# A change to a kernel

A Trainium2 kernel in raw Bass. Each change is traced through the code before it is run; then its result is given, and at the end why.

## The inputs

From the reference program:

~~~python
kernel_name = 'mk_seq_postln_d1_jaxref_r8_1ee1c7'
~~~

The reference program's inputs, by name, type and shape:

~~~text
L0_attn_x: float32 [16, 256, 128]
L0_attn_Wq: float32 [128, 128]
L0_attn_Wk: float32 [128, 128]
L0_attn_Wv: float32 [128, 128]
L0_attn_Wo: float32 [128, 128]
L0_attn_bo: float32 [128]
L0_ffn_ln1_g: float32 [128]
L0_ffn_ln1_b: float32 [128]
L0_ffn_ln2_g: float32 [128]
L0_ffn_ln2_b: float32 [128]
L0_ffn_wq: float32 [128, 128]
L0_ffn_bq: float32 [128]
L0_ffn_wk: float32 [128, 128]
L0_ffn_bk: float32 [128]
L0_ffn_wv: float32 [128, 128]
L0_ffn_bv: float32 [128]
L0_ffn_wo: float32 [128, 128]
L0_ffn_bo: float32 [128]
L0_ffn_gate_w: float32 [128, 8]
L0_ffn_gate_b: float32 [8]
L0_ffn_w1: float32 [8, 128, 512]
L0_ffn_b1: float32 [8, 512]
L0_ffn_w2: float32 [8, 512, 128]
L0_ffn_b2: float32 [8, 128]
~~~

## The kernel

This version passes the check below. Parts that the changes do not touch are left out, as marked.

~~~python
from contextlib import ExitStack
import concourse.bass as bass
from concourse import mybir
F32 = mybir.dt.float32
BF16 = mybir.dt.bfloat16
U32 = mybir.dt.uint32
I32 = mybir.dt.int32
ALU = mybir.AluOpType
ACT = mybir.ActivationFunctionType
AX = mybir.AxisListType
P = 128
B, S, D = 16, 256, 128
H, HD = 16, 8
HH = H // 2
BLK = S // P
JOBS = 2 * B
E, F = 8, 512
FC = F // P
TOK = B * S
# ... lines 20 to 23 left out
UNITS = (6, 8)
LATE_O = (5, 4)
EPS = 1e-5
SCALE = HD ** -0.5
# ... lines 28 to 36 stand in the diff
    return 0 if job < B else 1
def unit_base(job, layer):
    return job * (2 * UNITS[0]) if layer == 0 else job * (2 * UNITS[1]) - B * 2 * (UNITS[1] - UNITS[0])
def run_slots(eng, slot):
# ... lines 41 to 47 left out
    with eng.Fori(10, 14) as i:
        for par in range(2):
# ... lines 50 to 63 stand in the diff
    if not isinstance(value, int):
        eng.sem_inc(HOLDS[eng.engine], 1)
def is_job(k):
    return 0 <= k < JOBS
def seq_postln_kernel(nc, x, Wq, Wk, Wv, Wo, bo, ln1_g, ln1_b, ln2_g, ln2_b, wq, bq, wk, bk, wv, bv,
                      wo, bo1, gate_w, gate_b, w1, b1, w2, b2, out):
    with ExitStack() as ctx:
        def sb(name, shape, dt=F32):
            return ctx.enter_context(nc.sbuf_tensor(name, shape, dt))
        def psum(name, shape):
            return ctx.enter_context(nc.psum_tensor(name, shape, F32))
        def sem(name):
# ... lines 76 to 82 stand in the diff
        causal_b = sb("causal_b", [P, P], BF16)
# ... lines 84 to 90 stand in the diff
        bqk = sb("bqk", [P, 2])
        ln1 = sb("ln1", [P, 2])
        bv_all = sb("bv_all", [P, D])
        bo_all = sb("bo_all", [P, 2, D])
        ln2_all = sb("ln2_all", [P, 2, D])
# ... lines 96 to 102 stand in the diff
        b1_in = sb("b1_in", [E * FC, P])
        xin = sb("xin", [P, 2, BLK, D])
        xres = sb("xres", [P, 2, BLK, D])
        xhat = sb("xhat", [P, BLK, D])
# ... lines 107 to 116 left out
        probs = sb("probs", [P, 2, UNITS[1], 512])
# ... lines 118 to 136 left out
        hnT = sb("hnT", [P, S])
        logits = sb("logits", [P, BLK, E])
        top = sb("top", [P, BLK])
# ... lines 140 to 158 stand in the diff
        tT = sb("tT", [P, 3, D])
        wt = sb("wt", [P, 3, W_COLS])
        midT = sb("midT", [P, 3, F])
        resid = sb("resid", [P, 3, D])
        z = sb("z", [P, 3, D])
# ... lines 164 to 170 stand in the diff
        ps_exp = [psum(f"ps_exp{b}", [P, 512]) for b in range(2)]
        ps_acc = [psum(f"ps_acc{b}", [P, 512]) for b in range(2)]
        ps_mv = psum("ps_mv", [P, 512])
        ps_x = psum("ps_x", [P, 512])
        first_in = sem("first_in")
        consts_in = sem("consts_in")
        experts_in = sem("experts_in")
        biases_in = sem("biases_in")
# ... lines 179 to 184 left out
        rows_out = [sem(f"rows_out{p}") for p in range(2)]
        pads_out = sem("pads_out")
        trow_in = [sem(f"trow_in{p}") for p in range(6)]
        out_out = [sem(f"out_out{p}") for p in range(3)]
        consts_ready = sem("consts_ready")
        zeros_ready = sem("zeros_ready")
        b1_turned = sem("b1_turned")
        biases_ready = sem("biases_ready")
        max_scored = sem("max_scored")
        max_reduced = sem("max_reduced")
        exp_scored = sem("exp_scored")
        exp_done = sem("exp_done")
# ... lines 197 to 201 left out
        m_rows_ready = sem("m_rows_ready")
# ... lines 203 to 210 left out
        v_ready = sem("v_ready")
# ... lines 212 to 240 left out
        rank_step = sem("rank_step")
        base_moved = sem("base_moved")
        slots_ready = sem("slots_ready")
        plan_step = sem("plan_step")
        base_ready = sem("base_ready")
        plan_ready = sem("plan_ready")
        t_turned = sem("t_turned")
        tT_ready = sem("tT_ready")
        wt_ready = sem("wt_ready")
        resid_ready = sem("resid_ready")
        mid_scored = sem("mid_scored")
        midT_ready = sem("midT_ready")
        y_scored = sem("y_scored")
# ... lines 254 to 275 stand in the diff
                k, g, p = n + d, i + (par + d) // 2, (par + d) % 2
# ... lines 277 to 348 left out
            def slot(i, par, n):
# ... lines 350 to 355 left out
                if is_job(n + 2):
# ... lines 357 to 369 stand in the diff
                k, p = n + 1, (par + 1) % 2
                l = layer_of(k)
                r = 2 * p + hf
                done = unit_base(2 * i + par + 1, l) + hf * UNITS[l] + u
                bank = ps_max[u % 2]
                if u == 0:
                    pe.wait_ge(ops_in[r], 16 * LOAD_DMAS * (i + (par + 1) // 2 + 1))
                if not (k == 0 and hf == 0 and u < 2):
                    pe.wait_ge(max_reduced, done - 1)
# ... lines 379 to 389 left out
                else:
# ... lines 391 to 394 left out
                    last = nc.tensor.matmul(bank[:].rearrange("p (a s) -> p a s", a=4), ident_b[:],
                                            causal_b[:].unsqueeze(1).to_broadcast([P, 4, P]), start=False, stop=True,
                                            skip_group_check=True)
                last.then_inc(max_scored, 1)
            def exp_unit(i, par, n, hf, u):
# ... lines 400 to 410 stand in the diff
                    a, kb, w0, nw, q0 = u // 3, 0, 2 * (u % 3), 2, 0
# ... lines 412 to 419 left out
                last.then_inc(exp_scored, 1)
# ... lines 421 to 517 left out
            def gate(i, par, n):
# ... lines 519 to 522 left out
                last.then_inc(gated, 1)
            def rank(i, par, n):
# ... lines 525 to 527 left out
                nc.tensor.matmul(ps_x[:, 0:BLK * E], below_b[:], onehot_b[:].rearrange("p b e -> p (b e)"),
                                 start=True, stop=False, skip_group_check=True)
                nc.tensor.matmul(ps_x[:, E:BLK * E], ones_b[:], onehot_b[:, 0], start=False, stop=True, skip_group_check=True)
                for blk in range(BLK):
# ... lines 532 to 537 stand in the diff
                units = max(UNITS[layer_of(k)] for k in (n, n + 1) if is_job(k)) if is_job(n) or is_job(n + 1) else 8
                for u in range(units):
# ... lines 540 to 575 left out
                    if u == 6 and hf == 0 and is_job(n - 2) and layer_of(n - 2) == 1:
# ... lines 577 to 629 stand in the diff
                l = layer_of(n)
                job = 2 * i + par
                done = unit_base(job, l) + hf * UNITS[l] + u
# ... lines 633 to 639 stand in the diff
                              w2[e].rearrange("(c p) h -> p c h", p=P)).then_inc(experts_in, 16)
            def copy_max(i, par, n, d, hf):
# ... lines 642 to 645 left out
                nc.scalar.activation(m_rows[:, hf], ps_mv[0:TERMS * HH * BLK, 0:P],
                                     ACT.Copy).then_inc(m_rows_ready, 1)
# ... lines 648 to 674 left out
            def copy_acc(i, par, n, d, hf):
# ... lines 676 to 680 left out
                nc.scalar.activation(oT[:, hf], ps_acc[hf][:, 0:S], ACT.Copy).then_inc(acc_copied, 1)
            def copy_ooT(i, par, n):
# ... lines 683 to 685 left out
                nc.scalar.activation(ooT[:], ps_acc[1][:, 0:S], ACT.Copy).then_inc(ooT_ready, 1)
            def copy_hnT(i, par, n):
                act.wait_ge(hn_turned, 2 * i + par - 1 - B)
# ... lines 689 to 694 stand in the diff
                        exp_unit(i, par, n, hf, u)
# ... lines 696 to 713 left out
                    if u == 5 and hf == 1 and is_job(n + 3):
# ... lines 715 to 759 stand in the diff
                k = n + 1
                l = layer_of(k)
                job = 2 * i + par + 1
                done = unit_base(job, l) + hf * UNITS[l] + u
                dve.wait_ge(max_scored, done + 1)
# ... lines 765 to 874 left out
            def route(i, par, n, step):
# ... lines 876 to 894 left out
                if step < 4:
                    ins.then_inc(route_step, 1)
                else:
                    if n - 3 >= B:
                        dve.wait_ge(rank_step, RANK_STEPS * job)
                    nc.vector.tensor_tensor(onehot_b[:], rev[:].unsqueeze(1).to_broadcast([P, BLK, E]),
                                            first[:].unsqueeze(2).to_broadcast([P, BLK, E]), ALU.is_equal).then_inc(onehot_ready, 1)
# ... lines 902 to 923 stand in the diff
            dve.wait_ge(zeros_ready, 1)
            for a in range(2):
                ins = nc.vector.memset(v_aug[:, :, :, a:H:2, 16 * a + HD:16 * a + HD + 1].rearrange("p j b h c -> p (j b) h c"), 1.0)
            ins.then_inc(zeros_ready, 1)
            def step(i, par, n, hf):
                routed = is_job(n - 2) and layer_of(n - 2) == 1
                for u in range(8):
# ... lines 931 to 947 left out
                    else:
# ... lines 949 to 960 left out
                        if u == 6 and is_job(n + 3):
# ... lines 962 to 967 stand in the diff
                    dve.wait_ge(consts_ready, CONST_STEPS)
                step(i, par, n, 0)
                step(i, par, n, 1)
# ... lines 971 to 1050 stand in the diff
                done = unit_base(2 * i + par, 0) + hf * UNITS[0] + u
                hold(pool, exp_done, done + 1)
# ... lines 1053 to 1108 left out
            def make_rows(i, par, n):
# ... lines 1110 to 1123 left out
                nc.gpsimd.tensor_tensor(yg[:], yn_rows[:], ln2_all[:, 0].unsqueeze(1).to_broadcast([P, BLK, D]),
                                        ALU.mult).then_inc(y_gained, 1)
                hold(pool, y_gained, job + 1)
                nc.gpsimd.tensor_tensor(rows[:, p, :, 0:D], yg[:], ln2_all[:, 1].unsqueeze(1).to_broadcast([P, BLK, D]),
                                        ALU.add).then_inc(rows_ready, 1)
            def scatter_rows(i, par, n):
                p = (par - 3) % 2
# ... lines 1131 to 1138 stand in the diff
                n_const[0] += 1
                hold(pool, consts_ready, n_const[0])
            made(nc.gpsimd.memset(ones_b[:], 1.0))
# ... lines 1142 to 1144 left out
            made(nc.gpsimd.affine_select(out=below_b[:], in_=ones_b[:], compare_op=ALU.is_gt, fill=0.0, base=0,
                                         pattern=[[1, P]], channel_multiplier=-1))
            made(nc.gpsimd.tensor_scalar(causal_b[:], below_b[:], MASKED, None, ALU.mult))
            made(nc.gpsimd.memset(zero_rows[:].bitcast(U32), 0))
# ... lines 1149 to 1160 stand in the diff
            nc.gpsimd.dma_start(b1_in[:], b1.rearrange("e (c f) -> (e c) f", f=P)).then_inc(biases_in, 16)
            nc.gpsimd.dma_start(b2_all[:], b2.partition_broadcast(P)).then_inc(biases_in, 16)
# ... lines 1163 to 1165 left out
            def step(i, par, n, hf):
                for u in range(8):
# ... lines 1168 to 1182 left out
                    if u == 4 and hf == 0 and is_job(n + 3) and layer_of(n + 3) == 1:
# ... lines 1184 to 1189 stand in the diff
                step(i, par, n, 0)
# ... lines 1191 to 1236 stand in the diff
_FEATURE_MAJOR = ('L0_attn_Wq', 'L0_attn_Wk', 'L0_ffn_wq', 'L0_ffn_bq', 'L0_ffn_wk', 'L0_ffn_bk')
# ... lines 1238 to 1259 left out
~~~

## The check

Each version is built for the chip and then run in the instruction-level simulator with its race detector on. The run must end, and the outputs must be finite and agree with the reference within bounds. A version can fail by a data race, a semaphore race, a deadlock, NaN or inf, wrong values, a read of memory that it has not written, or a refusal by the build. The simulator fills memory that was never written with NaN and refuses most reads of bytes that still belong to an earlier tile. The race detector takes semaphore waits and drains, with what follows from them, as order. Queue order serves between TensorE's matmuls and transposes, except in the row-tile case below; on another engine it does not order a compute instruction's write after an earlier compute instruction's read, whatever the distance. It also counts as data races, when nothing orders them, two engines on one PSUM bank and 32-partition quadrant, reads included; two matmuls from different row tiles of one tiling mode into one bank and quadrant; and two Pool instructions in which different Q7 cores both read or both write the same 16 partitions, the cores being counted from each operand's start partition. A wait on an engine's compute instruction covers its earlier compute instructions. Most reads of SBUF or PSUM bytes last written under another tensor's name are refused, padding included.

## Change 1, to the kernel above

~~~diff
--- before.py
+++ after.py
@@ -28,9 +28,11 @@
 MASKED = -3.0e38
 ROW = 2 * D + 4
 TOKEN_AT = 2 * D
-REGION = TOK + P
+JOBS_OF = (11, B - 11)
+REGION = tuple(n * S + P for n in JOBS_OF)
 W_COLS = F + FC + D
-TILES = TOK // P + E - 1
+TILES_OF = tuple(n * S // P + E - 1 for n in JOBS_OF)
+TILES = sum(TILES_OF)
 ONE_ONE = 0x3F803F80
 NOWHERE = 1 << 20
 def layer_of(job):
@@ -50,14 +52,21 @@
             slot(i, par, 20 + par)
     for n in range(28, 34):
         slot(n // 2, n % 2, n)
+TILE_UNITS = {(31, 0): (3, 4, 5, 6, 7), (31, 1): range(8), (32, 0): (0, 2, 3, 4, 5, 6), (32, 1): (0, 1, 2, 4),
+              (33, 0): (4, 5, 6, 7), (33, 1): (0, 1)}
+TILE_STEPS = {at: t - 2 for t, at in enumerate((n, hf, u) for (n, hf), units in TILE_UNITS.items() for u in units)}
+assert len(TILE_STEPS) == TILES_OF[0]
 def run_tiles(eng, first, end, step):
-    for t in range(first, 6):
+    loops = (TILES - 2 - 30) // 6
+    for t in range(first, 30):
         step(0, t)
-    with eng.Fori(0, 5) as i:
-        for t in range(6, 12):
+    with eng.Fori(0, loops) as i:
+        for t in range(30, 36):
             step(i, t)
-    for t in range(36, end):
+    for t in range(30 + 6 * loops, end):
         step(0, t)
+def phase_of(job):
+    return 0 if job < JOBS_OF[0] else 1
 HOLDS = {}
 def hold(eng, sem, value):
     eng.wait_ge(sem, value)
@@ -76,7 +85,7 @@
             return ctx.enter_context(nc.semaphore(name))
         parts_dram = nc.dram_tensor("parts_dram", [2, 2 * TERMS, HD, H, S], BF16).ap()
         x1_dram = nc.dram_tensor("x1_dram", [B, S, D], F32).ap()
-        rows_dram = nc.dram_tensor("rows_dram", [E * REGION + P, ROW], F32).ap()
+        rows_dram = [nc.dram_tensor(f"rows_dram{ph}", [E * REGION[ph] + P, ROW], F32).ap() for ph in range(2)]
         out_rows = out.rearrange("b s d -> (b s) d")
         ident = sb("ident", [P, P])
         ident_b = sb("ident_b", [P, P], BF16)
@@ -84,7 +93,6 @@
         below_b = sb("below_b", [P, P], BF16)
         ones_b = sb("ones_b", [P, P], BF16)
         zero_rows = sb("zero_rows", [TERMS, HH * S], BF16)
-        eps = sb("eps", [P, 1])
         minus_half = sb("minus_half", [P, BLK])
         w_in = sb("w_in", [P, 2, 3, D])
         w_out = sb("w_out", [P, 2, D])
@@ -96,7 +104,7 @@
         gate_w_sb = sb("gate_w_sb", [P, E])
         gate_b_all = sb("gate_b_all", [P, E])
         rev = sb("rev", [P, E])
-        region_at = sb("region_at", [P, E])
+        region_at = sb("region_at", [P, 2, E])
         w1_all = sb("w1_all", [P, E * W_COLS])
         w2_sb = sb("w2_sb", [P, E * FC * D])
         b2_all = sb("b2_all", [P, E, D])
@@ -140,19 +148,19 @@
         is_top = sb("is_top", [P, BLK, E])
         first = sb("first", [P, BLK])
         onehot_b = sb("onehot_b", [P, BLK, E], BF16)
-        base = sb("base", [P, E])
+        base = sb("base", [P, 2, E])
         at = sb("at", [P, BLK, E])
         slot_u = sb("slot_u", [P, 2, BLK], U32)
         pad_rows = sb("pad_rows", [P, ROW])
-        base_i = sb("base_i", [P, E], I32)
+        base_i = sb("base_i", [P, 2, E], I32)
         count_i = sb("count_i", [P, E], I32)
         passed_rows = sb("passed_rows", [P, E])
         ends = sb("ends", [P, 4, E])
-        tile_no = sb("tile_no", [P, TILES, E])
-        past = sb("past", [P, TILES, E])
+        tile_no = sb("tile_no", [P, TILES_OF[0], E])
+        past = sb("past", [P, TILES_OF[0], E])
         tile_e = sb("tile_e", [P, TILES])
         tile_row = sb("tile_row", [P, TILES])
-        row_terms = sb("row_terms", [P, TILES, E])
+        row_terms = sb("row_terms", [P, TILES_OF[0], E])
         tile_e_i = sb("tile_e_i", [P, TILES], I32)
         tile_row_i = sb("tile_row_i", [P, TILES], I32)
         trow = sb("trow", [P, 6, ROW])
@@ -164,7 +172,7 @@
         zst = sb("zst", [P, 3, 6])
         zmv = sb("zmv", [P, 3, 2])
         tokens = sb("tokens", [P, 6, 1], U32)
-        zsd = sb("zsd", [P, 3])
+        zve = sb("zve", [P, 3])
         zrstd = sb("zrstd", [P, 3])
         zout = sb("zout", [P, 3, D])
         ps_max = [psum(f"ps_max{b}", [P, 512]) for b in range(2)]
@@ -254,22 +262,25 @@
         z_ready = sem("z_ready")
         z_stats = sem("z_stats")
         z_moments = sem("z_moments")
-        z_sd = sem("z_sd")
+        z_var = sem("z_var")
         z_rstd = sem("z_rstd")
         z_out = sem("z_out")
         for e in (nc.vector, nc.gpsimd, nc.sync):
             HOLDS[e.engine] = sem(f"holds{len(HOLDS) % 3}")
         ROUTE_STEPS = 3
+        PLAN_STEPS = 10
         RANK_STEPS = 2
         N_CONSTS = 6 + 2 + 2 + 3 + 2 + 2
         CONST_STEPS = 19
         IDENT_STEPS = 3
         block = ctx.enter_context(nc.Block())
-        def pad_regions(eng, experts):
-            eng.wait_ge(base_ready, 1)
+        def exp_bank(n, u):
+            return ps_exp[u % 2 if n < JOBS - 1 else 0]
+        def pad_regions(eng, ph, experts):
+            eng.wait_ge(base_ready, ph + 1)
             for e in experts:
-                at_row = eng.value_load(base_i[0:1, e:e + 1], min_val=0, max_val=E * REGION)
-                eng.dma_start(rows_dram[bass.ds(at_row, P)], pad_rows[:]).then_inc(pads_out, 16)
+                at_row = eng.value_load(base_i[0:1, ph, e:e + 1], min_val=0, max_val=E * REGION[ph])
+                eng.dma_start(rows_dram[ph][bass.ds(at_row, P)], pad_rows[:]).then_inc(pads_out, 16)
         @block.sync
         def _(sp):
             def load_input(i, par, n, d):
@@ -357,13 +368,41 @@
                     store_parts(i, par, n, 2)
                 if is_job(n):
                     load_max(i, par, n, 0, 1)
+                if n == JOBS - 2:
+                    pad_regions(sp, 0, range(0, E, 2))
+                    pad_behind(0)
                 if is_job(n + 2):
                     load_ops(i, par, n, 2, 0)
                 if is_job(n + 1):
                     load_max(i, par, n, 1, 0)
                 if is_job(n - 1) and layer_of(n - 1) == 0:
                     store_x1(i, par, n)
+                if n == JOBS - 2:
+                    rows_complete(0)
+                    for t in range(3):
+                        load_t(0, t)
+            def load_t(i, t):
+                ph = 0 if t < TILES_OF[0] else 1
+                at_row = sp.value_load(tile_row_i[0:1, bass.ds(6 * i + t, 1)], min_val=0, max_val=E * REGION[ph])
+                if t >= 6:
+                    hold(sp, t_turned, 6 * i + t - 5)
+                    hold(sp, resid_ready, 6 * i + t - 5)
+                sp.dma_start(trow[:, t % 6], rows_dram[ph][bass.ds(at_row, P)]).then_inc(trow_in[t % 6], 16)
+            def rows_complete(ph):
+                sp.wait_ge(plan_ready, ph + 1)
+                for p in range(2):
+                    jobs = (sum(JOBS_OF[:ph + 1]) + 1 - p) // 2
+                    sp.wait_ge(rows_out[p], 32 * jobs)
+                sp.wait_ge(pads_out, 16 * (E + 1) * (ph + 1))
+            def pad_behind(ph):
+                sp.dma_start(rows_dram[ph][E * REGION[ph]:E * REGION[ph] + P], pad_rows[:]).then_inc(pads_out, 16)
             run_slots(sp, slot)
+            for t in range(3, TILES_OF[0]):
+                load_t(0, t)
+            pad_regions(sp, 1, range(0, E, 2))
+            pad_behind(1)
+            rows_complete(1)
+            run_tiles(sp, TILES_OF[0], TILES, load_t)
         @block.tensor
         def _(pe):
             def max_unit(i, par, n, hf, u):
@@ -400,11 +439,11 @@
                 l = layer_of(n)
                 r = 2 * par + hf
                 done = unit_base(2 * i + par, l) + hf * UNITS[l] + u
-                bank = ps_exp[u % 2]
+                bank = exp_bank(n, u)
                 if u == 0:
                     pe.wait_ge(m_in[r], 16 * (i + 1))
                 if not (n == 0 and hf == 0 and u < 2):
-                    pe.wait_ge(exp_done, done - 1)
+                    pe.wait_ge(exp_done, done - 1 if n < JOBS - 1 else done)
                 if l == 1:
                     a, kb, w0, nw, q0 = u // 4, u // 2 % 2, 2 * (u % 2), 2, 0
                 elif u % 3 < 2:
@@ -532,6 +571,47 @@
                     last = nc.tensor.matmul(ps_x[:, BLK * E:(BLK + 1) * E], ones_b[:], onehot_b[:, blk],
                                             start=(blk == 0), stop=(blk == BLK - 1), skip_group_check=True)
                 last.then_inc(ranked, 1)
+            def turn_t(i, t):
+                pe.wait_ge(trow_in[t % 6], 16 * (i + t // 6 + 1))
+                if t >= 1:
+                    pe.wait_ge(tT_ready, 6 * i + t)
+                nc.tensor.transpose(ps_mv[:, 0:P], trow[:, t % 6, 0:D], ident[:]).then_inc(t_turned, 1)
+            def mid_t(i, t):
+                bank = ps_max[t % 2]
+                pe.wait_ge(tT_ready, 6 * i + t + 1)
+                pe.wait_ge(wt_ready, 6 * i + t + 1)
+                if t >= 2:
+                    pe.wait_ge(midT_ready, 6 * i + t - 1)
+                for c in range(FC):
+                    last = nc.tensor.matmul(bank[:, c * P:(c + 1) * P], wt[:, t % 3, c * P:(c + 1) * P], tT[:, t % 3],
+                                            start=True, stop=True, skip_group_check=True)
+                last.then_inc(mid_scored, 1)
+            def y_t(i, t, number):
+                to = ps_exp[1][:, 0:D]
+                e = pe.value_load(tile_e_i[0:1, bass.ds(number, 1)], min_val=0, max_val=E - 1)
+                pe.wait_ge(midT_ready, 6 * i + t + 1)
+                if t >= 1:
+                    pe.wait_ge(z_ready, 6 * i + t)
+                for c in range(FC):
+                    last = nc.tensor.matmul(to, midT[:, t % 3, c * P:(c + 1) * P],
+                                            w2_sb[:, bass.ds(e * F + c * D, D)], start=(c == 0), stop=(c == FC - 1),
+                                            skip_group_check=True)
+                last.then_inc(y_scored, 1)
+            def expert_step(i, t):
+                if t == -2:
+                    pe.wait_ge(experts_in, 16 * 2 * E)
+                    pe.wait_ge(max_reduced, unit_base(JOBS, 1))
+                    pe.wait_ge(m_rows_ready, 2 * JOBS)
+                    pe.wait_ge(v_ready, JOBS)
+                    pe.wait_ge(exp_done, unit_base(JOBS - 1, 1))
+                if t in (0, TILES_OF[0]):
+                    pe.wait_ge(plan_ready, 1 + t // TILES_OF[0])
+                if t + 2 < TILES:
+                    turn_t(i, t + 2)
+                if 0 <= t + 1 < TILES:
+                    mid_t(i, t + 1)
+                if 0 <= t:
+                    y_t(i, t, 6 * i + t)
             pe.wait_ge(consts_ready, IDENT_STEPS)
             pe.wait_ge(first_in, 32)
             def step(i, par, n, hf):
@@ -577,53 +657,20 @@
                         gate(i, par, n)
                     if u == 7 and hf == 1 and is_job(n - 2) and layer_of(n - 2) == 1:
                         rank(i, par, n)
+                    if (n, hf, u) in TILE_STEPS:
+                        expert_step(0, TILE_STEPS[n, hf, u])
             def slot(i, par, n):
                 if n == -1:
                     pe.wait_ge(consts_in, 16 * N_CONSTS)
                     pe.wait_ge(consts_ready, CONST_STEPS)
+                    pe.wait_ge(biases_in, 16 * 2)
+                    nc.tensor.transpose(ps_acc[0][:, 0:E * FC], b1_in[:], ident[0:E * FC, 0:E * FC]).then_inc(b1_turned, 1)
+                if n == 0:
+                    pe.wait_ge(biases_ready, 1)
                 step(i, par, n, 0)
                 step(i, par, n, 1)
             run_slots(pe, slot)
-            pe.wait_ge(biases_in, 16 * 2)
-            pe.wait_ge(slots_ready, B)
-            nc.tensor.transpose(ps_x[:, 0:E * FC], b1_in[:], ident[0:E * FC, 0:E * FC]).then_inc(b1_turned, 1)
-            pe.wait_ge(biases_ready, 1)
-            pe.wait_ge(plan_ready, 1)
-            pe.wait_ge(experts_in, 16 * 2 * E)
-            def turn_t(i, t):
-                pe.wait_ge(trow_in[t % 6], 16 * (i + t // 6 + 1))
-                if t >= 2:
-                    pe.wait_ge(tT_ready, 6 * i + t - 1)
-                nc.tensor.transpose((ps_x, ps_exp[1])[t % 2][:, 0:P], trow[:, t % 6, 0:D], ident[:]).then_inc(t_turned, 1)
-            def mid_t(i, t):
-                bank = (ps_max[0], ps_max[1], ps_exp[0])[t % 3]
-                pe.wait_ge(tT_ready, 6 * i + t + 1)
-                pe.wait_ge(wt_ready, 6 * i + t + 1)
-                if t >= 3:
-                    pe.wait_ge(midT_ready, 6 * i + t - 2)
-                for c in range(FC):
-                    last = nc.tensor.matmul(bank[:, c * P:(c + 1) * P], wt[:, t % 3, c * P:(c + 1) * P], tT[:, t % 3],
-                                            start=True, stop=True, skip_group_check=True)
-                last.then_inc(mid_scored, 1)
-            def y_t(i, t, number):
-                bank = (ps_mv, ps_acc[0], ps_acc[1])[t % 3]
-                e = pe.value_load(tile_e_i[0:1, bass.ds(number, 1)], min_val=0, max_val=E - 1)
-                pe.wait_ge(midT_ready, 6 * i + t + 1)
-                if t >= 3:
-                    pe.wait_ge(z_ready, 6 * i + t - 2)
-                for c in range(FC):
-                    last = nc.tensor.matmul(bank[:, 0:D], midT[:, t % 3, c * P:(c + 1) * P],
-                                            w2_sb[:, bass.ds(e * F + c * D, D)], start=(c == 0), stop=(c == FC - 1),
-                                            skip_group_check=True)
-                last.then_inc(y_scored, 1)
-            def expert_step(i, t):
-                if t + 2 < TILES:
-                    turn_t(i, t + 2)
-                if 0 <= t + 1 < TILES:
-                    mid_t(i, t + 1)
-                if 0 <= t:
-                    y_t(i, t, 6 * i + t)
-            run_tiles(pe, -2, TILES, expert_step)
+            run_tiles(pe, TILES_OF[0] - 2, TILES, expert_step)
         @block.scalar
         def _(act):
             def exp_unit(i, par, n, hf, u):
@@ -633,7 +680,7 @@
                 act.wait_ge(exp_scored, done + 1)
                 if u == 0 and n >= 1:
                     act.wait_ge(pv_done, 2 * job - 2 + hf + 1)
-                nc.scalar.activation(probs[:, hf, u], ps_exp[u % 2][:], ACT.Exp, scale=SCALE).then_inc(exp_done, 1)
+                nc.scalar.activation(probs[:, hf, u], exp_bank(n, u)[:], ACT.Exp, scale=SCALE).then_inc(exp_done, 1)
             def load_expert(e):
                 act.dma_start(w1_all[:, e * W_COLS:e * W_COLS + F], w1[e]).then_inc(experts_in, 16)
                 act.dma_start(w2_sb[:, e * F:(e + 1) * F].rearrange("p (c h) -> p c h", c=FC),
@@ -689,6 +736,25 @@
                 if n - 3 >= B:
                     act.wait_ge(gated, 2 * i + par - 2 - B)
                 nc.scalar.activation(hnT[:], ps_x[:, 0:S], ACT.Copy).then_inc(hnT_ready, 1)
+            def relu_mid(i, t):
+                bank = ps_max[t % 2]
+                act.wait_ge(mid_scored, 6 * i + t + 1)
+                if t >= 3:
+                    act.wait_ge(y_scored, 6 * i + t - 2)
+                for c in range(FC):
+                    ins = nc.scalar.activation(midT[:, t % 3, c * P:(c + 1) * P], bank[:, c * P:(c + 1) * P], ACT.Relu,
+                                               bias=wt[:, t % 3, F + c:F + c + 1])
+                ins.then_inc(midT_ready, 1)
+            def copy_tT(i, t):
+                act.wait_ge(t_turned, 6 * i + t + 1)
+                if t >= 3:
+                    act.wait_ge(mid_scored, 6 * i + t - 2)
+                nc.scalar.activation(tT[:, t % 3], ps_mv[:, 0:P], ACT.Copy).then_inc(tT_ready, 1)
+            def expert_step(i, t):
+                if 0 <= t < TILES:
+                    relu_mid(i, t)
+                if t + 2 < TILES:
+                    copy_tT(i, t + 2)
             def step(i, par, n, hf):
                 for u in range(8):
                     if is_job(n) and u < UNITS[layer_of(n)]:
@@ -715,45 +781,24 @@
                         first_qk(i, par, n)
                     if u == 6 and hf == 1 and is_job(n + 3):
                         second_qk(i, par, n)
+                    if (n, hf, u) == (JOBS - 2, 0, 6):
+                        pad_regions(act, 0, range(1, E, 2))
+                    if (n, hf, u) in TILE_STEPS:
+                        expert_step(0, TILE_STEPS[n, hf, u])
             def slot(i, par, n):
+                if n == -1:
+                    by_expert = w1_all[:].rearrange("p (e w) -> p e w", e=E)
+                    act.wait_ge(b1_turned, 1)
+                    nc.scalar.activation(by_expert[:, :, F:F + FC], ps_acc[0][:, 0:E * FC].rearrange("p (e c) -> p e c", e=E),
+                                         ACT.Copy)
+                    nc.scalar.activation(by_expert[:, :, F + FC:W_COLS], b2_all[:], ACT.Copy).then_inc(biases_ready, 1)
                 if n == 0:
                     act.wait_ge(consts_in, 16 * N_CONSTS)
                 step(i, par, n, 0)
                 step(i, par, n, 1)
             run_slots(act, slot)
-            pad_regions(act, range(1, E, 2))
-            by_expert = w1_all[:].rearrange("p (e w) -> p e w", e=E)
-            act.wait_ge(b1_turned, 1)
-            nc.scalar.activation(by_expert[:, :, F:F + FC], ps_x[:, 0:E * FC].rearrange("p (e c) -> p e c", e=E), ACT.Copy)
-            nc.scalar.activation(by_expert[:, :, F + FC:W_COLS], b2_all[:], ACT.Copy).then_inc(biases_ready, 1)
-            def relu_mid(i, t):
-                bank = (ps_max[0], ps_max[1], ps_exp[0])[t % 3]
-                act.wait_ge(mid_scored, 6 * i + t + 1)
-                if t >= 3:
-                    act.wait_ge(y_scored, 6 * i + t - 2)
-                for c in range(FC):
-                    ins = nc.scalar.activation(midT[:, t % 3, c * P:(c + 1) * P], bank[:, c * P:(c + 1) * P], ACT.Relu,
-                                               bias=wt[:, t % 3, F + c:F + c + 1])
-                ins.then_inc(midT_ready, 1)
-            def copy_tT(i, t):
-                act.wait_ge(t_turned, 6 * i + t + 1)
-                if t >= 3:
-                    act.wait_ge(mid_scored, 6 * i + t - 2)
-                nc.scalar.activation(tT[:, t % 3], (ps_x, ps_exp[1])[t % 2][:, 0:P], ACT.Copy).then_inc(tT_ready, 1)
-            def deviation_t(i, t):
-                r = t % 3
-                act.wait_ge(z_moments, 6 * i + t + 1)
-                if t >= 3:
-                    act.wait_ge(z_rstd, 6 * i + t - 2)
-                nc.scalar.activation(zsd[:, r:r + 1], zmv[:, r, 1:2], ACT.Sqrt, bias=eps[:]).then_inc(z_sd, 1)
-            def expert_step(i, t):
-                if 0 <= t < TILES:
-                    relu_mid(i, t)
-                if t + 2 < TILES:
-                    copy_tT(i, t + 2)
-                if 0 <= t - 1:
-                    deviation_t(i, t - 1)
-            run_tiles(act, -2, TILES + 1, expert_step)
+            pad_regions(act, 1, range(1, E, 2))
+            run_tiles(act, TILES_OF[0] - 2, TILES, expert_step)
         @block.vector
         def _(dve):
             def reduce_unit(i, par, n, hf, u):
@@ -902,22 +947,129 @@
             def place(i, par, n, step):
                 job = 2 * i + par - 3 - B
                 p = (par - 3) % 2
+                ph = phase_of(n - 3 - B)
                 if step == 0:
                     dve.wait_ge(ranked, job + 1)
                     if n - 4 >= B:
                         dve.wait_ge(base_moved, job)
                     nc.vector.tensor_tensor(at[:], ps_x[:, 0:BLK * E].rearrange("p (b e) -> p b e", b=BLK),
-                                            base[:].unsqueeze(1).to_broadcast([P, BLK, E]), ALU.add).then_inc(rank_step, 1)
+                                            base[:, ph].unsqueeze(1).to_broadcast([P, BLK, E]), ALU.add).then_inc(rank_step, 1)
                 if step == 1:
                     dve.wait_ge(rank_step, RANK_STEPS * job + 1)
                     nc.vector.tensor_tensor(at[:], at[:], onehot_b[:], ALU.mult).then_inc(rank_step, 1)
-                    nc.vector.tensor_tensor(base[:], base[:], ps_x[:, BLK * E:(BLK + 1) * E], ALU.add).then_inc(base_moved, 1)
+                    nc.vector.tensor_tensor(base[:, ph], base[:, ph], ps_x[:, BLK * E:(BLK + 1) * E], ALU.add).then_inc(base_moved, 1)
                 if step == 2:
                     dve.wait_ge(rank_step, RANK_STEPS * job + 2)
                     if n - 5 >= B:
                         dve.wait_ge(rows_out[p], 32 * (i + (par - 3) // 2 - B // 2))
                     with nc.allow_low_precision(reason="whole numbers, one of them not zero"):
                         nc.vector.tensor_reduce(slot_u[:, p], at[:], AX.X, ALU.add).then_inc(slots_ready, 1)
+            def plan(ph, step):
+                n_tiles = TILES_OF[ph]
+                of = slice(ph * TILES_OF[0], ph * TILES_OF[0] + n_tiles)
+                per_tile = [P, n_tiles, E]
+                done = ph * PLAN_STEPS + step
+                if step == 0:
+                    dve.wait_ge(base_moved, sum(JOBS_OF[:ph + 1]))
+                    if ph == 1:
+                        dve.wait_ge(plan_ready, 1)
+                    nc.vector.tensor_copy(base_i[:, ph], base[:, ph]).then_inc(base_ready, 1)
+                    ins = nc.vector.scalar_tensor_tensor(out=count_i[:], in0=base[:, ph], scalar=float(P - 1),
+                                                         in1=region_at[:, ph], op0=ALU.add, op1=ALU.subtract)
+                else:
+                    dve.wait_ge(plan_step, done)
+                if step == 1:
+                    ins = nc.vector.tensor_scalar(count_i[:], count_i[:], 7, None, ALU.arith_shift_right)
+                if step == 2:
+                    ins = nc.vector.tensor_copy(ends[:, 0], count_i[:])
+                if step == 3:
+                    nc.vector.tensor_scalar(passed_rows[:], ends[:, 0], -float(P), float(REGION[ph]), ALU.mult, ALU.add)
+                if step in (3, 4, 5):
+                    t, by = step - 3, 1 << (step - 3)
+                    nc.vector.tensor_copy(ends[:, t + 1, 0:by], ends[:, t, 0:by])
+                    ins = nc.vector.tensor_tensor(ends[:, t + 1, by:E], ends[:, t, by:E], ends[:, t, 0:E - by], ALU.add)
+                if step == 6:
+                    ins = nc.vector.tensor_tensor(past[:, 0:n_tiles], tile_no[:, 0:n_tiles],
+                                                  ends[:, 3].unsqueeze(1).to_broadcast(per_tile), ALU.is_ge)
+                if step == 7:
+                    nc.vector.tensor_reduce(tile_e[:, of], past[:, 0:n_tiles], AX.X, ALU.add)
+                    ins = nc.vector.tensor_tensor(row_terms[:, 0:n_tiles], past[:, 0:n_tiles],
+                                                  passed_rows[:].unsqueeze(1).to_broadcast(per_tile), ALU.mult)
+                if step == 8:
+                    nc.vector.tensor_scalar(tile_e_i[:, of], tile_e[:, of], float(E - 1), None, ALU.min)
+                    ins = nc.vector.tensor_reduce(tile_row[:, of], row_terms[:, 0:n_tiles], AX.X, ALU.add)
+                if step == 9:
+                    ins = nc.vector.scalar_tensor_tensor(out=tile_row[:, of], in0=tile_no[:, 0:n_tiles, 0], scalar=float(P),
+                                                         in1=tile_row[:, of], op0=ALU.mult, op1=ALU.add)
+                if step < PLAN_STEPS:
+                    ins.then_inc(plan_step, 1)
+                else:
+                    nc.vector.tensor_scalar(tile_row_i[:, of], tile_row[:, of], float(E * REGION[ph]), None,
+                                            ALU.min).then_inc(plan_ready, 1)
+            def pick_expert(i, t, number):
+                if t in (0, TILES_OF[0]):
+                    dve.wait_ge(plan_ready, 1 + t // TILES_OF[0])
+                e = dve.value_load(tile_e_i[0:1, bass.ds(number, 1)], min_val=0, max_val=E - 1)
+                if t >= 3:
+                    dve.wait_ge(midT_ready, 6 * i + t - 2)
+                    dve.wait_ge(resid_ready, 6 * i + t - 2)
+                nc.vector.tensor_copy(wt[:, t % 3], w1_all[:, bass.ds(e * W_COLS, W_COLS)]).then_inc(wt_ready, 1)
+            def residual_t(i, t):
+                dve.wait_ge(trow_in[t % 6], 16 * (i + t // 6 + 1))
+                dve.wait_ge(wt_ready, 6 * i + t + 1)
+                if t >= 3:
+                    dve.wait_ge(z_ready, 6 * i + t - 2)
+                nc.vector.tensor_tensor(resid[:, t % 3], trow[:, t % 6, D:2 * D], wt[:, t % 3, F + FC:W_COLS], ALU.add)
+                if t >= 6:
+                    dve.wait_ge(out_out[t % 3], 16 * (2 * i + t // 3 - 1))
+                nc.vector.tensor_copy(tokens[:, t % 6],
+                                      trow[:, t % 6, TOKEN_AT:TOKEN_AT + 1].bitcast(U32)).then_inc(resid_ready, 1)
+            def add_t(i, t):
+                dve.wait_ge(y_scored, 6 * i + t + 1)
+                dve.wait_ge(resid_ready, 6 * i + t + 1)
+                if t >= 3:
+                    dve.wait_ge(z_out, 6 * i + t - 2)
+                nc.vector.tensor_tensor(z[:, t % 3], ps_exp[1][:, 0:D], resid[:, t % 3],
+                                        ALU.add).then_inc(z_ready, 1)
+            def statistics_t(i, t):
+                dve.wait_ge(z_ready, 6 * i + t + 1)
+                if t >= 3:
+                    dve.wait_ge(z_moments, 6 * i + t - 2)
+                nc.vector.bn_stats(zst[:, t % 3], z[:, t % 3]).then_inc(z_stats, 1)
+            def mean_var_t(i, t):
+                hold(dve, z_stats, 6 * i + t + 1)
+                nc.vector.bn_aggr(zmv[:, t % 3], zst[:, t % 3]).then_inc(z_moments, 1)
+            def add_eps_t(i, t):
+                r = t % 3
+                dve.wait_ge(z_moments, 6 * i + t + 1)
+                if t >= 3:
+                    dve.wait_ge(z_rstd, 6 * i + t - 2)
+                nc.vector.tensor_scalar(zve[:, r:r + 1], zmv[:, r, 1:2], EPS, None, ALU.add).then_inc(z_var, 1)
+            def out_t(i, t):
+                r = t % 3
+                dve.wait_ge(z_rstd, 6 * i + t + 1)
+                if t >= 3:
+                    dve.wait_ge(out_out[r], 16 * (2 * i + t // 3))
+                nc.vector.tensor_scalar(zout[:, r], z[:, r], zmv[:, r, 0:1], zrstd[:, r:r + 1],
+                                        ALU.subtract, ALU.mult).then_inc(z_out, 1)
+            def expert_step(i, t):
+                if t == -2:
+                    dve.wait_ge(biases_ready, 1)
+                    dve.wait_ge(experts_in, 16 * 2 * E)
+                if 0 <= t - 1 < TILES:
+                    add_t(i, t - 1)
+                if -1 <= t and t + 1 < TILES:
+                    residual_t(i, t + 1)
+                if 0 <= t - 1 < TILES:
+                    statistics_t(i, t - 1)
+                if 0 <= t - 2:
+                    out_t(i, t - 2)
+                if 0 <= t - 1 < TILES:
+                    mean_var_t(i, t - 1)
+                if t + 2 < TILES:
+                    pick_expert(i, t + 2, 6 * i + t + 2)
+                if 0 <= t - 1 < TILES:
+                    add_eps_t(i, t - 1)
             for r in range(4):
                 nc.vector.memset(q_ops[:, r].rearrange("p h s -> p (h s)").bitcast(U32), 0)
             nc.vector.memset(v_aug[:], 0.0).then_inc(zeros_ready, 1)
@@ -962,6 +1114,10 @@
                             rest_qk(i, par, n)
                         if u < 4 and routed:
                             route(i, par, n, u + 1)
+                    if n == B + JOBS_OF[0] + 2 and 3 <= 8 * hf + u <= 3 + PLAN_STEPS:
+                        plan(0, 8 * hf + u - 3)
+                    if (n, hf, u) in TILE_STEPS:
+                        expert_step(0, TILE_STEPS[n, hf, u])
             def slot(i, par, n):
                 if n == 0:
                     dve.wait_ge(consts_in, 16 * N_CONSTS)
@@ -971,80 +1127,9 @@
             run_slots(dve, slot)
             for t in range(3):
                 place((JOBS + 2) // 2, 0, JOBS + 2, t)
-            plan = [0]
-            def chained(ins):
-                ins.then_inc(plan_step, 1)
-                plan[0] += 1
-                dve.wait_ge(plan_step, plan[0])
-            dve.wait_ge(slots_ready, B)
-            per_tile = [P, TILES, E]
-            nc.vector.tensor_copy(base_i[:], base[:]).then_inc(base_ready, 1)
-            chained(nc.vector.scalar_tensor_tensor(out=count_i[:], in0=base[:], scalar=float(P - 1), in1=region_at[:],
-                                                   op0=ALU.add, op1=ALU.subtract))
-            chained(nc.vector.tensor_scalar(count_i[:], count_i[:], 7, None, ALU.arith_shift_right))
-            chained(nc.vector.tensor_copy(ends[:, 0], count_i[:]))
-            nc.vector.tensor_scalar(passed_rows[:], ends[:, 0], -float(P), float(REGION), ALU.mult, ALU.add)
-            for t, by in enumerate((1, 2, 4)):
-                nc.vector.tensor_copy(ends[:, t + 1, 0:by], ends[:, t, 0:by])
-                chained(nc.vector.tensor_tensor(ends[:, t + 1, by:E], ends[:, t, by:E], ends[:, t, 0:E - by], ALU.add))
-            chained(nc.vector.tensor_tensor(past[:], tile_no[:], ends[:, 3].unsqueeze(1).to_broadcast(per_tile), ALU.is_ge))
-            nc.vector.tensor_reduce(tile_e[:], past[:], AX.X, ALU.add)
-            chained(nc.vector.tensor_tensor(row_terms[:], past[:], passed_rows[:].unsqueeze(1).to_broadcast(per_tile), ALU.mult))
-            nc.vector.tensor_scalar(tile_e_i[:], tile_e[:], float(E - 1), None, ALU.min)
-            chained(nc.vector.tensor_reduce(tile_row[:], row_terms[:], AX.X, ALU.add))
-            chained(nc.vector.scalar_tensor_tensor(out=tile_row[:], in0=tile_no[:, :, 0], scalar=float(P), in1=tile_row[:],
-                                                   op0=ALU.mult, op1=ALU.add))
-            nc.vector.tensor_scalar(tile_row_i[:], tile_row[:], float(E * REGION), None, ALU.min).then_inc(plan_ready, 1)
-            def pick_expert(i, t, number):
-                e = dve.value_load(tile_e_i[0:1, bass.ds(number, 1)], min_val=0, max_val=E - 1)
-                if t >= 3:
-                    dve.wait_ge(midT_ready, 6 * i + t - 2)
-                    dve.wait_ge(resid_ready, 6 * i + t - 2)
-                nc.vector.tensor_copy(wt[:, t % 3], w1_all[:, bass.ds(e * W_COLS, W_COLS)]).then_inc(wt_ready, 1)
-            def add_t(i, t):
-                dve.wait_ge(y_scored, 6 * i + t + 1)
-                dve.wait_ge(resid_ready, 6 * i + t + 1)
-                if t >= 3:
-                    dve.wait_ge(z_out, 6 * i + t - 2)
-                nc.vector.tensor_tensor(z[:, t % 3], (ps_mv, ps_acc[0], ps_acc[1])[t % 3][:, 0:D], resid[:, t % 3],
-                                        ALU.add).then_inc(z_ready, 1)
-            def statistics_t(i, t):
-                dve.wait_ge(z_ready, 6 * i + t + 1)
-                if t >= 3:
-                    dve.wait_ge(z_moments, 6 * i + t - 2)
-                nc.vector.bn_stats(zst[:, t % 3], z[:, t % 3]).then_inc(z_stats, 1)
-            def mean_var_t(i, t):
-                hold(dve, z_stats, 6 * i + t + 1)
-                nc.vector.bn_aggr(zmv[:, t % 3], zst[:, t % 3]).then_inc(z_moments, 1)
-            def invert_t(i, t):
-                r = t % 3
-                dve.wait_ge(z_sd, 6 * i + t + 1)
-                if t >= 3:
-                    dve.wait_ge(z_out, 6 * i + t - 2)
-                nc.vector.reciprocal(zrstd[:, r:r + 1], zsd[:, r:r + 1]).then_inc(z_rstd, 1)
-            def out_t(i, t):
-                r = t % 3
-                dve.wait_ge(z_rstd, 6 * i + t + 1)
-                if t >= 3:
-                    dve.wait_ge(out_out[r], 16 * (2 * i + t // 3))
-                nc.vector.tensor_scalar(zout[:, r], z[:, r], zmv[:, r, 0:1], zrstd[:, r:r + 1],
-                                        ALU.subtract, ALU.mult).then_inc(z_out, 1)
-            dve.wait_ge(biases_ready, 1)
-            dve.wait_ge(experts_in, 16 * 2 * E)
-            def expert_step(i, t):
-                if 0 <= t - 1 < TILES:
-                    add_t(i, t - 1)
-                if 0 <= t - 2:
-                    invert_t(i, t - 2)
-                if 0 <= t - 1 < TILES:
-                    statistics_t(i, t - 1)
-                if 0 <= t - 2:
-                    out_t(i, t - 2)
-                if 0 <= t - 1 < TILES:
-                    mean_var_t(i, t - 1)
-                if t + 2 < TILES:
-                    pick_expert(i, t + 2, 6 * i + t + 2)
-            run_tiles(dve, -2, TILES + 2, expert_step)
+            for t in range(PLAN_STEPS + 1):
+                plan(1, t)
+            run_tiles(dve, TILES_OF[0] - 2, TILES + 2, expert_step)
         @block.gpsimd
         def _(pool):
             def mask_unit(i, par, n, hf, u):
@@ -1131,8 +1216,23 @@
                 hold(pool, slots_ready, 2 * i + par - 2 - B)
                 for blk in range(BLK):
                     nc.gpsimd.indirect_dma_start(
-                        out=rows_dram, out_offset=bass.IndirectOffsetOnAxis(ap=slot_u[:, p, blk:blk + 1], axis=0),
+                        out=rows_dram[phase_of(n - 3 - B)], out_offset=bass.IndirectOffsetOnAxis(ap=slot_u[:, p, blk:blk + 1], axis=0),
                         in_=rows[:, p, blk, :], in_offset=None).then_inc(rows_out[p], 16)
+            def deviation_t(i, t):
+                r = t % 3
+                hold(pool, z_var, 6 * i + t + 1)
+                nc.gpsimd.tensor_tensor(zrstd[:, r:r + 1], zve[:, r:r + 1], minus_half[:, 0:1], ALU.pow).then_inc(z_rstd, 1)
+            def scatter_t(i, t):
+                r = t % 3
+                hold(pool, z_out, 6 * i + t + 1)
+                nc.gpsimd.indirect_dma_start(
+                    out=out_rows, out_offset=bass.IndirectOffsetOnAxis(ap=tokens[:, t % 6], axis=0),
+                    in_=zout[:, r], in_offset=None, bounds_check=TOK - 1, oob_is_err=False).then_inc(out_out[r], 16)
+            def expert_step(i, t):
+                if 0 <= t - 2:
+                    scatter_t(i, t - 2)
+                if 0 <= t - 1 < TILES:
+                    deviation_t(i, t - 1)
             n_const = [0]
             def made(ins):
                 ins.then_inc(consts_ready, 1)
@@ -1149,12 +1249,13 @@
             for r in range(4):
                 made(nc.gpsimd.memset(k_ops[:, r].rearrange("p h s -> p (h s)").bitcast(U32), ONE_ONE))
             made(nc.gpsimd.memset(minus_half[:], -0.5))
-            made(nc.gpsimd.memset(eps[:], EPS))
             made(nc.gpsimd.iota(rev[:], [[-1, E]], base=E, channel_multiplier=0, allow_small_or_imprecise_dtypes=True))
-            made(nc.gpsimd.iota(region_at[:], [[REGION, E]], base=0, channel_multiplier=0, allow_small_or_imprecise_dtypes=True))
+            for ph in range(2):
+                made(nc.gpsimd.iota(region_at[:, ph], [[REGION[ph], E]], base=0, channel_multiplier=0,
+                                    allow_small_or_imprecise_dtypes=True))
             made(nc.gpsimd.tensor_copy(base[:], region_at[:]))
             made(nc.gpsimd.iota(token_no[:], [[P, BLK]], base=0, channel_multiplier=1, allow_small_or_imprecise_dtypes=True))
-            made(nc.gpsimd.iota(tile_no[:], [[1, TILES], [0, E]], base=0, channel_multiplier=0, allow_small_or_imprecise_dtypes=True))
+            made(nc.gpsimd.iota(tile_no[:], [[1, TILES_OF[0]], [0, E]], base=0, channel_multiplier=0, allow_small_or_imprecise_dtypes=True))
             made(nc.gpsimd.memset(pad_rows[:], 0.0))
             made(nc.gpsimd.iota(pad_rows[:, TOKEN_AT:TOKEN_AT + 1].bitcast(I32), [[0, 1]], base=NOWHERE, channel_multiplier=0))
             assert n_const[0] == CONST_STEPS
@@ -1184,6 +1285,8 @@
                         normalise_input(i, par, n)
                     if u == 3 and hf == 0 and is_job(n - 3) and layer_of(n - 3) == 1:
                         scatter_rows(i, par, n)
+                    if (n, hf, u) in TILE_STEPS:
+                        expert_step(0, TILE_STEPS[n, hf, u])
             def slot(i, par, n):
                 if n == 0:
                     hold(pool, consts_in, 16 * N_CONSTS)
@@ -1191,46 +1294,9 @@
                 step(i, par, n, 1)
             run_slots(pool, slot)
             scatter_rows((JOBS + 2) // 2, 0, JOBS + 2)
-            def add_b2(i, t):
-                hold(pool, wt_ready, 6 * i + t + 1)
-                hold(pool, trow_in[t % 6], 16 * (i + t // 6 + 1))
-                if t >= 3:
-                    hold(pool, z_ready, 6 * i + t - 2)
-                if t >= 6:
-                    hold(pool, out_out[t % 3], 16 * (2 * i + t // 3 - 1))
-                nc.gpsimd.tensor_copy(tokens[:, t % 6], trow[:, t % 6, TOKEN_AT:TOKEN_AT + 1].bitcast(U32))
-                nc.gpsimd.tensor_tensor(resid[:, t % 3], trow[:, t % 6, D:2 * D], wt[:, t % 3, F + FC:W_COLS],
-                                        ALU.add).then_inc(resid_ready, 1)
-            def scatter_t(i, t):
-                r = t % 3
-                hold(pool, resid_ready, 6 * i + t + 1)
-                hold(pool, z_out, 6 * i + t + 1)
-                nc.gpsimd.indirect_dma_start(
-                    out=out_rows, out_offset=bass.IndirectOffsetOnAxis(ap=tokens[:, t % 6], axis=0),
-                    in_=zout[:, r], in_offset=None, bounds_check=TOK - 1, oob_is_err=False).then_inc(out_out[r], 16)
-            def expert_step(i, t):
-                if t + 1 < TILES:
-                    add_b2(i, t + 1)
-                if 0 <= t - 2:
-                    scatter_t(i, t - 2)
-            run_tiles(pool, -1, TILES + 2, expert_step)
+            run_tiles(pool, TILES_OF[0] - 2, TILES + 2, expert_step)
             for r in range(3):
-                hold(pool, out_out[r], 16 * TILES // 3)
-        @block.sync
-        def _(sp):
-            pad_regions(sp, range(0, E, 2))
-            sp.dma_start(rows_dram[E * REGION:E * REGION + P], pad_rows[:]).then_inc(pads_out, 16)
-            sp.wait_ge(plan_ready, 1)
-            for p in range(2):
-                sp.wait_ge(rows_out[p], 16 * B)
-            sp.wait_ge(pads_out, 16 * (E + 1))
-            def load_t(i, t):
-                at_row = sp.value_load(tile_row_i[0:1, bass.ds(6 * i + t, 1)], min_val=0, max_val=E * REGION)
-                if t >= 6:
-                    hold(sp, t_turned, 6 * i + t - 5)
-                    hold(sp, resid_ready, 6 * i + t - 5)
-                sp.dma_start(trow[:, t % 6], rows_dram[bass.ds(at_row, P)]).then_inc(trow_in[t % 6], 16)
-            run_tiles(sp, 0, TILES, load_t)
+                hold(pool, out_out[r], 16 * ((TILES + 2 - r) // 3))
 _INS = ['L0_attn_x', 'L0_attn_Wq', 'L0_attn_Wk', 'L0_attn_Wv', 'L0_attn_Wo', 'L0_attn_bo', 'L0_ffn_ln1_g', 'L0_ffn_ln1_b',
         'L0_ffn_ln2_g', 'L0_ffn_ln2_b', 'L0_ffn_wq', 'L0_ffn_bq', 'L0_ffn_wk', 'L0_ffn_bk', 'L0_ffn_wv', 'L0_ffn_bv',
         'L0_ffn_wo', 'L0_ffn_bo', 'L0_ffn_gate_w', 'L0_ffn_gate_b', 'L0_ffn_w1', 'L0_ffn_b1', 'L0_ffn_w2', 'L0_ffn_b2']
~~~

### Trace

1. The diff in order.
 - Constants: `JOBS_OF = (11, 5)`, per-phase `REGION`, `TILES_OF`, `TILES`.
 - Loop shape: `TILE_UNITS`, `TILE_STEPS`, a new `run_tiles`, `phase_of`.
 - DRAM: `rows_dram` becomes two tensors.
 - SBUF: `eps` goes; `region_at`, `base` and `base_i` gain a phase axis; `zsd` becomes `zve`; `z_sd` becomes `z_var`.
 - PSUM: `exp_bank` puts job 31 on `ps_exp[0]`. Tiles use `ps_mv`, `ps_max` and `ps_exp[1]`; the b1 transpose uses `ps_acc[0]`.
 - SP: phase 0 pads and tile loads from slot 30 on.
 - PE, ACT, DVE and Pool: `expert_step` inside slots 31 to 33. `plan` is split by phase, the residual moves to DVE and the deviation to Pool.
 - Constants on Pool and the final waits change.

2. Counts. `TILES_OF` = (22+7, 10+7) = (29, 17), `TILES` = 46. `TILE_UNITS` holds 5+8+6+4+4+2 = 29, so the assert holds and t runs -2..26. `loops` = (46-2-30)//6 = 2: static 27..29, loop 30..41, tail 42 up. In the loop the largest t+2 is 43, below 46. Loads: 0..2 in slot 30, 3..28 after the slots, then 29, 30..41, 42..45. Each tile appears once. Constants: `eps` is removed and one iota added, so 19 stands.

3. Do phases match jobs? `phase_of(n - 3 - B)` gives j=10 at n=29 (phase 0) and j=11 at n=30 (phase 1). The runtime loop covers n=20..27, traced with n=20 and 21, and j=8 at most is phase 0 throughout. `plan(0, 0)` runs at n=29, u=3 with `base_moved >= 11`; steps 0..10 occupy units 3..13. Phase 1 moves `base[:, 1]`, other bytes.

4. The plan's arithmetic: `REGION` = (2944, 1408). A tile's row is e*REGION + (t - earlier tiles)*128, with `tile_no` local to the phase. Tiles past the end clamp to E*REGION, where `pad_behind` writes P rows. Each region has n*256+128 rows, so a pad at `base` fits. Ten increments of `plan_step` per phase match `done = ph * 10 + step`, and scratch reuse in phase 1 starts after `plan_ready >= 1`. Values and order agree.

5. Can `rows_out` or `pads_out` waits be met by other increments? Phase 0 asks for 32*6=192 and 32*5=160; even j in 0..10 number 6, odd 5. j=11's slots at n=30 wait for `rows_out[1] >= 32*(15-2-8)` = 160 before `slots_ready`, so its scatter cannot mix with j=9. j=12 waits likewise for 192. `pads_out`: nine DMAs make 144. ACT's phase 1 pads need `base_ready >= 2`, which DVE gives after `residual_t`, which waits `trow_in` from loads issued after `rows_complete(0)`. The Trainium skill warns about DMAs sharing a semaphore; here the full total is asked for each time.

6. PSUM banks. b1 transpose: PE waits `biases_in >= 32`, ACT waits `b1_turned`, PE waits `biases_ready` before slot 0. `b2_all` is covered for ACT through the same chain. Whether slot -1 itself uses `ps_acc[0]` lies in omitted lines. For tiles, PE at t=-2 waits `max_reduced >= 448`, `m_rows_ready >= 64`, `v_ready >= 32` and `exp_done >= unit_base(31,1)` = 496-64 = 432. That frees `ps_max`, `ps_mv` and `ps_exp[1]`. Job 31's exp units use bank 0 on both PE and ACT, with `exp_done >= done`: 432 for its first unit, 433 for the next.

7. One-deep tile banks. `turn_t(t)` waits `tT_ready >= t`; `mid_t(t)` waits `midT_ready >= t-1` over two banks; `y_t(t)` waits `z_ready >= t`, and `add_t(t-1)` is the reader. At step 0: PE turns 2, mids 1, then y 0 needs `relu_mid(0)`, which ACT runs first in its step 0 on `mid_scored >= 1` from PE step -1. At step 10: y 10 needs `z_ready >= 10`, from DVE's `add_t(9)`, first in its step 10, needing y 9. No cycle among the tile steps.

8. DVE and Pool reuse.
 - `zmv`: `mean_var_t(t)` overwrites what `out_t(t-3)` and `add_eps_t(t-3)` read. `hold(dve, z_stats, t+1)` waits on a bn_stats issued after both.
 - `zrstd`: Pool's write at t has only `z_var >= t+1`. DVE's `add_eps_t(t)` is in step t+1, while `out_t(t-3)` is in step t-1, so the increment covers the read.
 - `zve`: `z_rstd >= t-2` guards it.
 - `tokens`: rewritten on `out_out[t%3] >= 16*(t//3-1)`; t=6 asks 16, scatter 0.
 - Pool's scatter no longer waits `resid_ready`, but `z_out` comes from DVE after the tokens copy.
 - `resid`: `z_ready >= t-2`. `wt`: `midT_ready` and `resid_ready`. `trow`: `t_turned` and `resid_ready >= t-5`.
 Nothing left unordered among these.

9. Phase boundary. SP waits `base_ready >= 2` after load 28, which itself needs `t_turned >= 23`. DVE reaches `plan(1, ...)` after step 26, which needs trow up to 27 on its own queue and PE tiles up to 28, all loaded. `place` for n=34 needs `ranked` from PE at (33,1,7), past PE's last in-slot step at (33,1,1). Pool's last `scatter_rows` follows its step 26. PE's turn 29 comes after its slots. Load 29 is then reachable. The waits at t=29 on PE and DVE ask `plan_ready >= 2`; DVE picks 29 in step 27, after `plan(1)`.

10. In-slot cycles. ACT's first step at (31,0,3) waits for PE, which waits `m_rows_ready >= 64`. If ACT's last `copy_max` came later than that unit, both would stop. `load_max(i, par, n, 0, 1)` shows that this copy belongs to slot 31; its unit is in the omitted lines, and likewise the unit of `v_ready`. The gaps in `TILE_UNITS` fit a schedule drawn around such work, but the printed lines do not prove it.

11. Build. New operands: the Pool `pow` on [P,1] SBUF fp32, DVE `tensor_scalar` add, DVE reading one PSUM input in `add_t`. Pool touches no PSUM. SBUF shrinks (`tile_no` from 39 to 29). SP now has 8 pad loads plus 40 tile `value_load`s traced; the register budget is not printed. `zve` and both planes of `region_at` and `base` are written before their reads.

12. End: `out_out[r]` asks 16*(48//3)=256, 16*15 and 16*15, matching 16, 15 and 15 tiles of 46.

13. Weighing: no fault is certain. The riskiest new access is the tile reuse of `ps_mv` and `ps_exp[1]` during job 31, closed by the waits at t=-2 and by `exp_bank`. What remains is a deadlock through omitted unit positions, then a register refusal. The forecast is a pass.

Verdict before the run: it passes the check (chance of passing: 77 in 100).

### Result

The version passed the check.

## Why change 1 passed

A near version failed with a data race:

~~~text
PsumBankConflict: PSUM bank conflict (core 0): Activation READ(ps_mv) and the earlier PE WRITE(ps_mv) both use PSUM bank 6, partitions 0-31, and nothing orders them: the earlier instruction is PE instruction #3823 and engine Activation is only synchronized with PE instructions through #3818.
Prior Instruction I-5449 :  PE Matmult wait:S[trow_in1]>=16 out=[dt.float32@ps_mv_set+384:[[512, 128], [1, 128]]] in=[dt.float32@ident_set:[[128, 128], [1, 128]], dt.float32@trow_set+260:[[1560, 128], [1, 128]]] start_tensor_calc=True stop_tensor_calc=True is_transpose=True tile_size=(128, 128) tile_position=(0, 0)  update:S[t_turned]++1
[cut]
~~~

From that version to this one (the hunks that bear on the fault; 4 others are left out):

~~~diff
--- before.py
+++ after.py
@@ -572,7 +574,7 @@
             def turn_t(i, t):
                 pe.wait_ge(trow_in[t % 6], 16 * (i + t // 6 + 1))
-                if t >= 2:
-                    pe.wait_ge(tT_ready, 6 * i + t - 1)
-                nc.tensor.transpose(ps_mv[:, (2 + t % 2) * P:(3 + t % 2) * P], trow[:, t % 6, 0:D], ident[:]).then_inc(t_turned, 1)
+                if t >= 1:
+                    pe.wait_ge(tT_ready, 6 * i + t)
+                nc.tensor.transpose(ps_mv[:, 0:P], trow[:, t % 6, 0:D], ident[:]).then_inc(t_turned, 1)
             def mid_t(i, t):
                 bank = ps_max[t % 2]
@@ -586,9 +588,9 @@
                 last.then_inc(mid_scored, 1)
             def y_t(i, t, number):
-                to = ps_mv[:, (t % 2) * P:(t % 2 + 1) * P]
+                to = ps_exp[1][:, 0:D]
                 e = pe.value_load(tile_e_i[0:1, bass.ds(number, 1)], min_val=0, max_val=E - 1)
                 pe.wait_ge(midT_ready, 6 * i + t + 1)
-                if t >= 2:
-                    pe.wait_ge(z_ready, 6 * i + t - 1)
+                if t >= 1:
+                    pe.wait_ge(z_ready, 6 * i + t)
                 for c in range(FC):
                     last = nc.tensor.matmul(to, midT[:, t % 3, c * P:(c + 1) * P],
@@ -747,5 +750,5 @@
                 if t >= 3:
                     act.wait_ge(mid_scored, 6 * i + t - 2)
-                nc.scalar.activation(tT[:, t % 3], ps_mv[:, (2 + t % 2) * P:(3 + t % 2) * P], ACT.Copy).then_inc(tT_ready, 1)
+                nc.scalar.activation(tT[:, t % 3], ps_mv[:, 0:P], ACT.Copy).then_inc(tT_ready, 1)
             def expert_step(i, t):
                 if 0 <= t < TILES:
@@ -1027,5 +1030,5 @@
                 if t >= 3:
                     dve.wait_ge(z_out, 6 * i + t - 2)
-                nc.vector.tensor_tensor(z[:, t % 3], ps_mv[:, (t % 2) * P:(t % 2 + 1) * P], resid[:, t % 3],
+                nc.vector.tensor_tensor(z[:, t % 3], ps_exp[1][:, 0:D], resid[:, t % 3],
                                         ALU.add).then_inc(z_ready, 1)
             def statistics_t(i, t):
~~~

The easiest break was a tile's PSUM bank being written by PE while another engine still read the previous tile. `turn_t` writes `ps_mv[:, 0:P]` under `pe.wait_ge(tT_ready, 6 * i + t)` for `t >= 1`, so transpose 1 waits for `copy_tT(0)`. `copy_tT` in turn waits `t_turned`.

The near version used two quarters of `ps_mv`, and its `tT_ready` wait began only at `t >= 2`. Transpose 1, at offset (2+1)*128 = 384 as the message prints, could run while ACT copied tile 0 at offset 256. The columns are disjoint, but the bank is the same. The message names an Activation READ; that it is `copy_tT(0)` is likely, since its instruction line is cut.

The y product also shared `ps_mv` there. That would likely conflict too, but no message shows it. It now uses `ps_exp[1]` with `z_ready >= 6 * i + t`. Job 31's exp units are confined to `ps_exp[0]` by `exp_bank`, and `exp_done >= 432` precedes the first tile step.

The deciding rule is per bank and 32-partition quadrant, not per address. The message and the Trainium skill's PSUM page agree on it, and there it is a real chip hazard.

The trace in hindsight. Steps 6 and 7 decided it: they pair each tile bank with its reader's semaphore and recount 448, 432 and the one-tile lag correctly. Step 9 has a false detail, "PE tiles up to 28": DVE's step 26 waits `y_scored >= 26`, that is tile 25, which PE issues in step 25 after turning tile 27 at most. The conclusion stands, since the real need is smaller.

Step 10 left the units of `copy_max` and of the `v_ready` producer in omitted lines, step 6 left slot -1's use of `ps_acc[0]` there, and step 11 left the register budget open. The pass settles all of these for the simulator and the build.

To carry over. When tile work is moved into fewer PSUM banks beside other work, check that each new TensorE write waits for the last read of that whole bank by another engine. Separate columns of one bank give no protection.
